# Two-layer graph network with segment mean, layer normalisation and segment maximum

A Trainium2 kernel in raw Bass, and a series of changes to it. Each change is traced through the code, then its result is given.

The kernel runs as four blocks over 100352 padded edges, in 196 tiles of 512, and 50 blocks of 128 nodes. The first block projects `x` into `a_t` and `bb_t` and prepares masks from the edge lists; the second fetches those rows per tile, scans along the edges and stores to `sum_t`. The third runs the node update of the first layer as a pipeline through `staged`: Pool gathers, the tensor engine transposes and multiplies, the scalar engine copies out of PSUM, and the vector engine does the mean, the residual and the normalisation on two slots per buffer. The fourth gathers `p_t` per tile, scans for a maximum into `max_t`, and forms the output per node block, either beside the tiles or after them according to `late`. Within a block every cross-engine order comes from a counting semaphore, and each wait names the count that the producers must have reached.

## The inputs

The reference program's inputs, by name, type and shape:

~~~text
x: float32 [6250, 128]
src: int32 [100000]
dst: int32 [100000]
edge_weight: float32 [100000]
L0_gnn_Wm1: float32 [256, 256]
L0_gnn_bm1: float32 [256]
L0_gnn_Wm2: float32 [256, 256]
L0_gnn_bm2: float32 [256]
L0_gnn_Wm3: float32 [256, 128]
L0_gnn_bm3: float32 [128]
L0_gnn_Wn1: float32 [256, 256]
L0_gnn_bn1: float32 [256]
L0_gnn_Wn2: float32 [256, 128]
L0_gnn_bn2: float32 [128]
L1_gnn_Wm: float32 [257, 128]
L1_gnn_bm: float32 [128]
L1_gnn_W1: float32 [256, 128]
L1_gnn_b1: float32 [128]
L1_gnn_W2: float32 [128, 128]
L1_gnn_b2: float32 [128]
~~~

## The kernel

This version passes the check below. Parts that the changes do not touch are left out, as marked.

~~~python
from contextlib import ExitStack
import numpy as np
import concourse.bass as bass
from concourse import mybir
from concourse.alu_op_type import AluOpType as ALU
F32 = mybir.dt.float32
F32R = mybir.dt.float32r
BF16 = mybir.dt.bfloat16
I32 = mybir.dt.int32
ACT = mybir.ActivationFunctionType
N, E, D, H = 6250, 100000, 128, 256
P = 128
T = 512
G = T // P
U = 4
IT = -(-E // (T * U))
TILES = IT * U
EP = TILES * T
ROWS = EP // P
NB = -(-N // P)
NB += NB % 2
NP = NB * P
FAR = float(NP)
RESTART = -3.0e38
EPS = 1e-5
AHEAD = 2
LATE = sum(1 for _ in range(U + AHEAD, EP // T, U))
WIN = 64
SPAN_ROWS = EP // (2 * T)
def at_least(eng, sem, value):
    if isinstance(value, int) and value <= 0:
        return
    eng.wait_ge(sem, value)
def over(eng, body, count):
    body(0)
    with eng.Fori(1, count - 1) as i:
        body(i)
    body(count - 1)
def staged(eng, body, stages):
    lead = (stages + 3) // 2
    pairs = (NB + stages - 1 + 1) // 2
    full = NB // 2
    def pair(j, fixed):
        for u in range(2):
            k = 2 * j + u
            live = [not fixed or 0 <= k - s < NB for s in range(stages)]
            if any(live):
                body(k, u, live)
    for j in range(lead):
        pair(j, True)
    with eng.Fori(lead, full) as j:
        pair(j, False)
    for j in range(full, pairs):
        pair(j, True)
def col(t, i):
    return t[:, bass.ds(i, 1)] if not isinstance(i, int) else t[:, i:i + 1]
def rows(t, i, n=P):
    return t[n * i:n * i + n, :] if isinstance(i, int) else t[bass.ds(i * n, n), :]
def program(nc, d):
    ctx = ExitStack()
    with ctx:
        def sb(name, shape, dt=F32):
            return ctx.enter_context(nc.sbuf_tensor(name, shape, dt))
        def sem(name):
            return ctx.enter_context(nc.semaphore(name))
        def dram(name, shape, dt=F32):
            return nc.dram_tensor(name, shape, dt, kind="Internal").ap()
# ... lines 68 to 95 left out
        b2 = sb("b2", [P, D])
        eps = sb("eps", [P, 1])
        node = sb("node", [P, NB])
        node_i = sb("node_i", [P, NB], I32)
        in_win, in_high = sb("in_win", [P, 1]), sb("in_high", [P, 1])
        tile_first = sb("tile_first", [1, TILES], I32)
        span = sb("span", [1, 1], I32)
        late = sb("late", [1, 1], I32)
        src = sb("src", [P, ROWS], I32)
        dst = sb("dst", [P, ROWS], I32)
        cnt = sb("cnt", [P, NB + 1])
        last_i, last = sb("last_i", [P, ROWS], I32), sb("last", [P, ROWS])
        tiles_le = sb("tiles_le", [P, NB])
        fine = sb("fine", [P, NB])
        flag = sb("flag", [P, NB])
        rcp = sb("rcp", [P, NB])
        end_f = sb("end_f", [P, NB + 2])
        idx = sb("idx", [P, 2], I32)
        s_turn, s_aggr = sem("pool_turn"), sem("dve_aggr")
        bank = [ctx.enter_context(nc.psum_tensor(f"bank{i}", [P, 512], F32)) for i in range(8)]
        with ExitStack() as sx:
            def tmp(name, shape, dt=F32):
                return sx.enter_context(nc.sbuf_tensor(name, shape, dt))
            W = EP // P
            cur_i, prev_i = tmp("cur_i", [P, W], I32), tmp("prev_i", [P, W], I32)
            cur, prev = tmp("cur", [P, W]), tmp("prev", [P, W])
            keep, pen = tmp("keep", [P, W], BF16), tmp("pen", [P, W], BF16)
            two_i, two = tmp("two_i", [SPAN_ROWS, 2 * T], I32), tmp("two", [SPAN_ROWS, 2 * T])
            rel = tmp("rel", [SPAN_ROWS, 2 * T], BF16)
            tile_last = tmp("tile_last", [1, TILES], I32)
            first_f, tile_last_f = tmp("first_f", [1, TILES]), tmp("tile_last_f", [1, TILES])
            spans, widest = tmp("spans", [1, TILES]), tmp("widest", [1, 1])
            trails, latest, late_f = tmp("trails", [1, LATE]), tmp("latest", [1, 1]), tmp("late_f", [1, 1])
            C, IN = 5, NB // 10
            xb, xt = tmp("xb", [P, 2 * C, D]), tmp("xt", [P, 2, P])
            a_s, b_s = tmp("a_s", [P, 2 * C, H]), tmp("b_s", [P, 2, H])
            bb_s = tmp("bb_s", [P, 2 * C, 2, H], F32R)
# ... lines 133 to 142 left out
            def _(pool):
                pool.memset(diag[:, :], 0.0).then_inc(s_diag, 1)
                pool.wait_ge(s_diag, 1)
                pool.affine_select(out=diag[:, :], in_=diag[:, :], compare_op=ALU.not_equal, fill=1.0, base=1,
                                   pattern=[[-1, 2 * P]], channel_multiplier=1).then_inc(s_diag, 1)
                pool.iota(node_i[:, :], pattern=[[P, NB]], base=0, channel_multiplier=1).then_inc(s_iota, 1)
                loads = [
                    (cur_i[:, :], d["dst_cur"].rearrange("(p c) -> p c", p=P)),
# ... lines 151 to 156 left out
                for out, in_ in loads:
                    pool.dma_start(out, in_).then_inc(s_edges, 16)
                weights = [(t[:, :, :], d[name].rearrange("(a p) n -> p a n", p=P)) for name, t in (
                    ("L0_gnn_Wm2", wm2), ("L0_gnn_Wm3", wm3), ("L0_gnn_Wn1", wn1), ("L0_gnn_Wn2", wn2),
# ... lines 161 to 168 left out
                for out, in_ in weights:
                    pool.dma_start(out, in_).then_inc(s_w, 16)
                pool.wait_ge(s_mask, 2)
                pool.dma_start(keep_t.rearrange("(p c) -> p c", p=P), keep[:, :]).then_inc(s_mask_st, 16)
                pool.dma_start(pen_t.rearrange("(p c) -> p c", p=P), pen[:, :]).then_inc(s_mask_st, 16)
                pool.wait_ge(s_rel, 2)
                pool.dma_start(rel_t.rearrange("(p c) -> p c", c=2 * T), rel[:, :]).then_inc(s_mask_st, 16)
                pool.wait_ge(s_mask_st, 48)
                pool.wait_ge(s_w, 16 * len(weights))
            @block.sync
            def _(sp):
                sp.dma_start(wm1[:, :].rearrange("p (a n) -> p a n", a=2),
                             d["L0_gnn_Wm1"].rearrange("(a p) n -> p a n", p=P)).then_inc(s_wm1, 16)
                def chunk(t, i, h):
                    first = (i * 2 + h) * C * P
                    return t[bass.ds(first, C * P), :].rearrange("(c p) f -> p c f", p=P)
                for h in range(2):
                    sp.dma_start(xb[:, C * h:C * h + C, :], chunk(d["x"], 0, h)).then_inc(s_x[h], 16)
                sp.dma_start(bm1[:, :], d["L0_gnn_bm1"].partition_broadcast(P)).then_inc(s_bm1, 16)
                def body(i):
                    for h in range(2):
                        here, done = slice(C * h, C * h + C), i * 2 * C + C * h + C
                        if not past(i, 0, 2 * C):
                            nxt = chunk(d["x"], i + 1, h)
                            sp.wait_ge(s_xt_ps, done)
                            sp.dma_start(xb[:, here, :], nxt).then_inc(s_x[h], 16)
                        ra, rb = chunk(a_t, i, h), chunk(bb_t, i, h)
                        sp.wait_ge(s_a, done)
                        sp.dma_start(ra, a_s[:, here, :]).then_inc(s_ast[h], 16)
                        sp.wait_ge(s_bl, done)
                        sp.dma_start(rb, bb_s[:, here, :, :].rearrange("p c a f -> p c (a f)").bitcast(F32)).then_inc(s_bst[h], 16)
                over(sp, body, IN)
                for h in range(2):
                    sp.wait_ge(s_ast[h], 16 * IN)
                    sp.wait_ge(s_bst[h], 16 * IN)
            @block.tensor
            def _(pe):
                pe.wait_ge(s_diag, 2)
                pe.wait_ge(s_wm1, 16)
                def turn(i, b, s):
                    pe.wait_ge(s_x[s // C], i * 16 + 16)
                    at_least(pe, s_xt, b - 1)
                    pe.transpose(bank[s % 2][:, 0:P], xb[:, s, :], ident).then_inc(s_xt_ps, 1)
                turn(0, 0, 0)
                def body(i):
                    for s in range(2 * C):
                        b = i * 2 * C + s
                        if not past(i, s, 1):
                            turn(i + (s + 1) // (2 * C), b + 1, (s + 1) % (2 * C))
                        pe.wait_ge(s_xt, b + 1)
                        at_least(pe, s_a, b - 1)
                        pe.matmul(bank[2 + s % 2][:, 0:H], xt[:, s % 2, :], wm1[:, 0:H], start=True, stop=True)
                        at_least(pe, s_b, b - 1)
                        pe.matmul(bank[4 + s % 2][:, 0:H], xt[:, s % 2, :], wm1[:, H:2 * H], start=True, stop=True).then_inc(s_ab_ps, 1)
                over(pe, body, IN)
            @block.scalar
            def _(act):
                def turned(b, s):
                    at_least(act, s_ab_ps, b - 1)
                    act.wait_ge(s_xt_ps, b + 1)
                    act.copy(xt[:, s % 2, :], bank[s % 2][:, 0:P]).then_inc(s_xt, 1)
                def high(b, s):
                    act.wait_ge(s_b, b + 1)
                    act.copy(bb_s[:, s, 0, :], b_s[:, s % 2, :]).then_inc(s_bh, 1)
                turned(0, 0)
                def body(i):
                    for s in range(2 * C):
                        b = i * 2 * C + s
                        if not past(i, s, 1):
                            turned(b + 1, (s + 1) % (2 * C))
                        if s % C == 0:
                            at_least(act, s_ast[s // C], i * 16)
                        act.wait_ge(s_ab_ps, b + 1)
                        act.copy(a_s[:, s, :], bank[2 + s % 2][:, 0:H]).then_inc(s_a, 1)
                        if s % C == 1:
                            at_least(act, s_bst[s // C], i * 16)
                        if not (isinstance(b, int) and b == 0):
                            high(b - 1, (s - 1) % (2 * C))
                over(act, body, IN)
                high(NB - 1, 2 * C - 1)
            @block.vector
            def _(dve):
                dve.memset(eps[:, :], EPS)
                dve.memset(cnt[:, 0:1], 0.0)
                dve.memset(end_f[:, NB:NB + 2], 0.0)
                dve.wait_ge(s_edges, 6 * 16)
                dve.tensor_copy(cur[:, :], cur_i[:, :])
                dve.tensor_copy(prev[:, :], prev_i[:, :])
                dve.tensor_copy(two[:, :], two_i[:, :])
                dve.tensor_copy(first_f[:, :], tile_first[:, :])
                dve.tensor_copy(tile_last_f[:, :], tile_last[:, :])
                dve.tensor_copy(last[:, :], last_i[:, :])
                dve.wait_ge(s_iota, 1)
                dve.tensor_copy(node[:, :], node_i[:, :]).then_inc(s_cast, 1)
                dve.wait_ge(s_cast, 1)
                dve.tensor_tensor(keep[:, :], cur[:, :], prev[:, :], ALU.is_equal).then_inc(s_mask, 1)
                for c in range(2):
                    dve.tensor_scalar(rel[:, T * c:T * c + T], two[:, T * c:T * c + T], two[:, T * c:T * c + 1],
                                      None, ALU.subtract).then_inc(s_rel, 1)
                dve.wait_ge(s_mask, 1)
                dve.tensor_scalar(pen[:, :], keep[:, :], -RESTART, RESTART, ALU.mult, ALU.add).then_inc(s_mask, 1)
                def low(b, s):
                    dve.wait_ge(s_bh, b + 1)
                    dve.tensor_tensor(bb_s[:, s, 1, :], b_s[:, s % 2, :], bb_s[:, s, 0, :].bitcast(F32),
                                      ALU.subtract).then_inc(s_bl, 1)
                dve.wait_ge(s_bm1, 16)
                def body(i):
                    for s in range(2 * C):
                        b = i * 2 * C + s
                        dve.wait_ge(s_ab_ps, b + 1)
                        at_least(dve, s_bl, b - 1)
                        dve.tensor_tensor(b_s[:, s % 2, :], bank[4 + s % 2][:, 0:H], bm1[:, :], ALU.add).then_inc(s_b, 1)
                        if s % C == 1:
                            at_least(dve, s_bst[s // C], i * 16)
                        if not (isinstance(b, int) and b == 0):
                            low(b - 1, (s - 1) % (2 * C))
                over(dve, body, IN)
                low(NB - 1, 2 * C - 1)
                dve.tensor_scalar(in_high[:, :], node[:, 0:1], float(WIN), float(WIN), ALU.is_ge, ALU.mult).then_inc(s_span, 1)
                dve.tensor_tensor(spans[:, :], tile_last_f[:, :], first_f[:, :], ALU.subtract).then_inc(s_span, 1)
                dve.wait_ge(s_span, 2)
                dve.tensor_tensor(in_win[:, :], node[:, 0:1], in_high[:, :], ALU.subtract)
                dve.reduce_max(widest[:, :], spans[:, :], mybir.AxisListType.X).then_inc(s_span, 1)
                dve.wait_ge(s_span, 3)
                dve.tensor_copy(span[:, :], widest[:, :])
                dve.tensor_tensor(trails[:, :], node[0:1, 1:LATE + 1], first_f[:, U + AHEAD:TILES:U],
                                  ALU.subtract).then_inc(s_span, 1)
                dve.wait_ge(s_span, 4)
                dve.reduce_max(latest[:, :], trails[:, :], mybir.AxisListType.X).then_inc(s_span, 1)
                dve.wait_ge(s_span, 5)
                dve.tensor_scalar(late_f[:, :], latest[:, :], 0.0, None, ALU.max).then_inc(s_span, 1)
                dve.wait_ge(s_span, 6)
                dve.tensor_copy(late[:, :], late_f[:, :])
                dve.wait_ge(s_w, 16 * 17)
                dve.tensor_copy(wm2_hi[:, :, :], wm2[:, :, :]).then_inc(s_wm2, 1)
                dve.wait_ge(s_wm2, 1)
                dve.tensor_tensor(wm2_lo[:, :, :], wm2[:, :, :], wm2_hi[:, :, :].bitcast(F32), ALU.subtract)
        with ExitStack() as sx:
            def tmp(name, shape, dt=F32):
                return sx.enter_context(nc.sbuf_tensor(name, shape, dt))
# ... lines 309 to 343 left out
            def _(pool):
                def fetch_row(b):
                    pool.wait_ge(s_row_idx, b + 1)
                    at_least(pool, s_rowf, b)
                    pool.sem_inc(s_turn, 1)
                    pool.indirect_dma_start(row_i[:, :], None, d["dst_rows"], bass.IndirectOffsetOnAxis(
                        ap=row_idx[:, :], axis=0)).then_inc(s_row, 16)
                def gathers(both):
                    def body(i):
                        for s in range(U):
                            if s == 2:
                                fetch_row(i)
                            t = i * U + s
                            pool.wait_ge(s_idx, t + 1)
                            at_least(pool, s_pre, 2 * t - 2 * U + 2)
                            pool.sem_inc(s_turn, 1)
                            for j in range(G):
                                pool.indirect_dma_start(ga[:, s, j, :], None, a_t, bass.IndirectOffsetOnAxis(
                                    ap=ia[:, s, j:j + 1], axis=0)).then_inc(s_g[s], 16)
                                if both:
                                    pool.indirect_dma_start(gb[:, s, j, :], None, bb_t, bass.IndirectOffsetOnAxis(
                                        ap=ib[:, s, j:j + 1], axis=0)).then_inc(s_g[s], 16)
                    return lambda: over(pool, body, IT)
                either(pool, gathers(False), gathers(True))
                for b in range(IT, NB):
                    fetch_row(b)
            @block.sync
            def _(sp):
                def window(base, s):
                    for part in range(2):
                        sp.dma_start(win[WIN * part:WIN * part + WIN, s, :].bitcast(F32),
                                     bb_t[bass.ds(base, WIN), H * part:H * part + H]).then_inc(s_win[s], 16)
                def loads(short):
                    def run():
                        for s in range(U):
                            sp.dma_start(keep[:, s, :], keep_t[T * s:T * s + T].partition_broadcast(P)).then_inc(s_keep[s], 16)
                            if short:
                                sp.dma_start(rel[:, s, :], rel_t[T * s:T * s + T].partition_broadcast(P)).then_inc(s_rel[s], 16)
                                window(sp.value_load(tile_first[0:1, s:s + 1], min_val=0, max_val=N - 1), s)
                        def body(i):
                            for s in range(U):
                                t = i * U + s
                                if not ends(i, s, U):
                                    nxt = t + U
                                    kr = keep_t[bass.ds(nxt * T, T)].partition_broadcast(P)
                                    if short:
                                        rr = rel_t[bass.ds(nxt * T, T)].partition_broadcast(P)
                                        base = sp.value_load(tile_first[0:1, bass.ds(nxt, 1)], min_val=0, max_val=N - 1)
                                        sp.wait_ge(s_pre, 2 * t + 2)
                                        sp.dma_start(rel[:, s, :], rr).then_inc(s_rel[s], 16)
                                        window(base, s)
                                    sp.wait_ge(s_scan, 2 * t + 2)
                                    sp.dma_start(keep[:, s, :], kr).then_inc(s_keep[s], 16)
                                out = sum_t[bass.ds(t * T, T), :].rearrange("(j p) f -> p j f", p=P)
                                sp.wait_ge(s_out, 2 * t + 2)
                                sp.dma_start(out, rowed[:, s % 2, :, :]).then_inc(s_st[s % 2], 16)
                        over(sp, body, IT)
                    return run
                either(sp, loads(True), loads(False))
                for q in range(2):
                    sp.wait_ge(s_st[q], TILES // 2 * 16)
# ... lines 405 to 462 left out
                        def body(i):
                            for s in range(U):
                                t = i * U + s
                                if not ends(i, s, 1):
                                    pre_of(t + 1, (s + 1) % U)
                                layer2(t, s)
                                if not (isinstance(t, int) and t == 0):
                                    transpose_out(t - 1, (s - 1) % U)
# ... lines 471 to 505 left out
                        def body(i):
                            for s in range(U):
                                t = i * U + s
                                if not ends(i, s, 1):
                                    relu1(t + 1, (s + 1) % U)
                                relu2(t, s)
                                if not (isinstance(t, int) and t == 0):
                                    copy_out(t - 1, (s - 1) % U)
# ... lines 514 to 563 left out
                        def body(i):
                            for s in range(U):
                                t = i * U + s
                                if short and not ends(i, s, 1):
                                    low_part(t + 1, (s + 1) % U)
                                if short and not ends(i, s, 2):
                                    selection(i + (s + 2) // U, t + 2, (s + 2) % U)
                                scans(t, i, s)
                                if s == 0:
                                    coarse(i + 1)
                                if s == 1:
                                    fine_count(i)
                                if not ends(i, s, U):
                                    nxt = (i * U + U + s) * G
                                    dve.tensor_scalar(ia[:, s, :], src[:, bass.ds(nxt, G)], 1.0, None, ALU.mult)
                                    dve.tensor_scalar(ib[:, s, :], dst[:, bass.ds(nxt, G)], 1.0, None, ALU.mult).then_inc(s_idx, 1)
# ... lines 580 to 598 left out
        with ExitStack() as sx:
            def tmp(name, shape, dt=F32):
                return sx.enter_context(nc.sbuf_tensor(name, shape, dt))
# ... lines 602 to 619 left out
            (s_ht_ps, s_ht, s_m_ps, s_bf, s_agg, s_at_ps, s_at, s_h_ps, s_hn, s_u_ps, s_y1, s_y, s_st6, s_mv,
             s_sd, s_rs, s_z, s_zt_ps, s_zt, s_p_ps, s_p) = (sem("n1_" + x) for x in (
                 "ht_ps ht m_ps bf agg at_ps at h_ps hn u_ps y1 y st6 mv sd rs z zt_ps zt p_ps p").split())
            def loads(b, q, each=16):
                return each * ((b - q) // 2 + 1) if isinstance(b, int) else (each // 2) * (b - q) + each
            block = sx.enter_context(nc.Block())
            S = 8
            @block.gpsimd
            def _(pool):
                def step(k, u, live):
                    if live[0]:
                        pool.wait_ge(s_idx, k + 1)
                        at_least(pool, s_ht_ps, k - 1)
                        pool.sem_inc(s_turn, 1)
                        pool.indirect_dma_start(hg[:, u, :], None, sum_t, bass.IndirectOffsetOnAxis(
                            ap=idx[:, u:u + 1], axis=0)).then_inc(s_g[u], 16)
                staged(pool, step, 1)
            @block.sync
            def _(sp):
                def step(k, u, live):
                    v = 1 - u
                    if live[1]:
                        b = k - 1
                        r = rows(d["x"], b)
                        at_least(sp, s_at_ps, b - 1)
                        sp.dma_start(xa[:, v, :], r).then_inc(s_xa[v], 16)
                    if live[3]:
                        b = k - 3
                        r = rows(d["x"], b)
                        at_least(sp, s_y1, b - 1)
                        sp.dma_start(xr[:, v, :], r).then_inc(s_xr[v], 16)
                    if live[6]:
                        b = k - 6
                        r = rows(z_t, b)
                        sp.wait_ge(s_z, b + 1)
                        sp.dma_start(r, z[:, u, :]).then_inc(s_zst[u], 16)
                    if live[8]:
                        b = k - 8
                        r = rows(p_t, b)
                        sp.wait_ge(s_p, b + 1)
                        sp.dma_start(r, pr[:, u, :]).then_inc(s_pst[u], 16)
                staged(sp, step, 9)
                for q in range(2):
                    sp.wait_ge(s_zst[q], NB // 2 * 16)
                    sp.wait_ge(s_pst[q], NB // 2 * 16)
            @block.tensor
            def _(pe):
                def step(k, u, live):
                    v = 1 - u
                    if live[0]:
                        pe.wait_ge(s_g[u], loads(k, u))
                        at_least(pe, s_ht, k)
                        for h in range(2):
                            last = pe.transpose(bank[0][:, P * h:P * h + P], hg[:, u, P * h:P * h + P], ident)
                        last.then_inc(s_ht_ps, 1)
                    if live[1]:
                        b = k - 1
                        pe.wait_ge(s_ht, b + 1)
                        at_least(pe, s_agg, b)
                        for h in range(2):
                            last = pe.matmul(bank[1][:, 0:D], ht[:, v, P * h:P * h + P], wm3[:, h, :],
                                             start=(h == 0), stop=(h == 1))
                        last.then_inc(s_m_ps, 1)
                    if live[2]:
                        b = k - 2
                        pe.wait_ge(s_agg, b + 1)
                        pe.wait_ge(s_xa[u], loads(b, u))
                        at_least(pe, s_at, b)
                        pe.transpose(bank[2][:, 0:P], xa[:, u, :], ident)
                        pe.transpose(bank[2][:, P:2 * P], agg[:, u, :], ident).then_inc(s_at_ps, 1)
                    if live[3]:
                        b = k - 3
                        pe.wait_ge(s_at, b + 1)
                        at_least(pe, s_hn, 2 * b)
                        for m in range(2):
                            for h in range(2):
                                last = pe.matmul(bank[3][:, P * m:P * m + P], wn1[:, h, P * m:P * m + P],
                                                 at[:, v, P * h:P * h + P], start=(m == 0 and h == 0), stop=(m == 1 and h == 1))
                        last.then_inc(s_h_ps, 1)
                    if live[4]:
                        b = k - 4
                        pe.wait_ge(s_hn, 2 * b + 2)
                        at_least(pe, s_y, b)
                        for h in range(2):
                            last = pe.matmul(bank[4][:, 0:D], hn[:, u, P * h:P * h + P], wn2[:, h, :],
                                             start=(h == 0), stop=(h == 1))
                        last.then_inc(s_u_ps, 1)
                    if live[6]:
                        b = k - 6
                        pe.wait_ge(s_z, b + 1)
                        at_least(pe, s_zt, b)
                        pe.transpose(bank[5][:, 0:P], z[:, u, :], ident).then_inc(s_zt_ps, 1)
                    if live[7]:
                        b = k - 7
                        pe.wait_ge(s_zt, b + 1)
                        at_least(pe, s_p, b)
                        pe.matmul(bank[6][:, 0:D], zt[:, v, :], wd_s[:, 1, :], start=True, stop=True).then_inc(s_p_ps, 1)
                staged(pe, step, S)
            @block.scalar
            def _(act):
                def step(k, u, live):
                    v = 1 - u
                    if live[0]:
                        act.wait_ge(s_ht_ps, k + 1)
                        at_least(act, s_m_ps, k - 1)
                        act.copy(ht[:, u, :], bank[0][:, 0:H]).then_inc(s_ht, 1)
                    if live[2]:
                        b = k - 2
                        act.wait_ge(s_at_ps, b + 1)
                        at_least(act, s_h_ps, b - 1)
                        act.copy(at[:, u, :], bank[2][:, 0:2 * D]).then_inc(s_at, 1)
                    if live[3]:
                        b = k - 3
                        act.wait_ge(s_h_ps, b + 1)
                        at_least(act, s_u_ps, b - 1)
                        for m in range(2):
                            act.activation(hn[:, v, P * m:P * m + P], bank[3][:, P * m:P * m + P], ACT.Relu,
                                           bias=bn1[:, m:m + 1]).then_inc(s_hn, 1)
                    if live[5]:
                        b = k - 5
                        act.wait_ge(s_mv, b + 1)
                        at_least(act, s_rs, b - 1)
                        act.activation(sd[:, v:v + 1], mv[:, v, 1:2], ACT.Sqrt, bias=eps[:, :]).then_inc(s_sd, 1)
                    if live[6]:
                        b = k - 6
                        act.wait_ge(s_zt_ps, b + 1)
                        at_least(act, s_p_ps, b - 1)
                        act.copy(zt[:, u, :], bank[5][:, 0:P]).then_inc(s_zt, 1)
                    if live[7]:
                        b = k - 7
                        act.wait_ge(s_p_ps, b + 1)
                        at_least(act, s_pst[v], loads(b, v) - 16)
                        act.copy(pr[:, v, :], bank[6][:, 0:D]).then_inc(s_p, 1)
                staged(act, step, S)
            @block.vector
            def _(dve):
                def step(k, u, live):
                    v = 1 - u
                    if live[0]:
                        dve.wait_ge(s_g[u], loads(k, u))
                        dve.tensor_scalar(idx[:, u:u + 1], col(end_f, k + 2), 1.0, None, ALU.mult).then_inc(s_idx, 1)
                    if live[2]:
                        b = k - 2
                        at_least(dve, s_agg, b - 1)
                        dve.tensor_scalar(bf[:, u, :], bm3[:, :], col(flag, b), None, ALU.mult).then_inc(s_bf, 1)
                        dve.wait_ge(s_m_ps, b + 1)
                        dve.wait_ge(s_bf, b + 1)
                        at_least(dve, s_at_ps, b - 1)
                        dve.scalar_tensor_tensor(agg[:, u, :], bank[1][:, 0:D], col(rcp, b), bf[:, u, :],
                                                 ALU.mult, ALU.add).then_inc(s_agg, 1)
                    if live[5]:
                        b = k - 5
                        dve.wait_ge(s_xr[v], loads(b, v))
                        at_least(dve, s_y, b - 1)
                        dve.scalar_tensor_tensor(y1[:, v, :], xr[:, v, :], 2.0, bn2[:, :], ALU.mult, ALU.add).then_inc(s_y1, 1)
                        dve.wait_ge(s_u_ps, b + 1)
                        dve.wait_ge(s_y1, b + 1)
                        at_least(dve, s_z, b - 1)
                        dve.tensor_tensor(y[:, v, :], bank[4][:, 0:D], y1[:, v, :], ALU.add).then_inc(s_y, 1)
                        dve.wait_ge(s_y, b + 1)
                        dve.bn_stats(st6[:, v, :], y[:, v, :]).then_inc(s_st6, 1)
                        dve.wait_ge(s_st6, b + 1)
                        at_least(dve, s_sd, b - 1)
                        dve.sem_inc(s_aggr, 1)
                        dve.bn_aggr(mv[:, v, :], st6[:, v, :]).then_inc(s_mv, 1)
                    if live[6]:
                        b = k - 6
                        dve.wait_ge(s_sd, b + 1)
                        dve.reciprocal(rs[:, u:u + 1], sd[:, u:u + 1]).then_inc(s_rs, 1)
                        dve.wait_ge(s_rs, b + 1)
                        at_least(dve, s_zst[u], loads(b, u) - 16)
                        at_least(dve, s_zt_ps, b - 1)
                        dve.tensor_scalar(z[:, u, :], y[:, u, :], mv[:, u, 0:1], rs[:, u:u + 1],
                                          ALU.subtract, ALU.mult).then_inc(s_z, 1)
                for u in range(2):
                    dve.tensor_scalar(idx[:, u:u + 1], end_f[:, u:u + 1], 1.0, None, ALU.mult).then_inc(s_idx, 1)
                staged(dve, step, S)
        with ExitStack() as sx:
            def tmp(name, shape, dt=F32):
                return sx.enter_context(nc.sbuf_tensor(name, shape, dt))
            ia = tmp("ia1", [P, U, G], I32)
            gp = tmp("gp", [P, U, G, D])
            pen = tmp("pen1", [P, U, T], BF16)
            wt = tmp("wt", [1, U, T])
            sc = tmp("sc1", [P, 2, T])
            rowed = tmp("rowed1", [P, 2, G, D])
            s_idx = sem("l1_idx")
            s_g = [sem(f"l1_gather{s}") for s in range(U)]
            s_pen = [sem(f"l1_pen{s}") for s in range(U)]
            s_wt = [sem(f"l1_wt{s}") for s in range(U)]
            s_st = [sem(f"l1_store{s}") for s in range(2)]
            s_pre, s_scan, s_out_ps, s_out, s_zero = sem("l1_pre"), sem("l1_scan"), sem("l1_out_ps"), sem("l1_out"), sem("l1_zero")
            pre, back = bank[0:2], bank[2:4]
            mg, za = tmp("mg", [P, D]), tmp("za", [P, D])
# ... lines 814 to 824 left out
            OLDEST = 4
            PEEL = OLDEST + 1
            def due(i, ago):
                return not isinstance(i, int) or 0 <= i - ago < NB
            def layer(eng, step):
                def iterate(count, tiles, blocks):
                    def body(i):
                        for s in range(U):
                            step(i, s, tiles, blocks)
# ... lines 834 to 841 left out
                            step(i, s, False, True)
                trail = eng.value_load(late[0:1, 0:1], min_val=0, max_val=N)
                with eng.If(trail < 1):
                    iterate(IT, True, True)
                    remaining(IT)
                with eng.Else():
                    iterate(IT, True, False)
                    iterate(NB, False, True)
                    remaining(NB)
            def final(i):
                return isinstance(i, int) and i == IT - 1
            block = sx.enter_context(nc.Block())
            @block.gpsimd
            def _(pool):
                def step(i, s, tiles, blocks):
                    t = i * U + s
                    if blocks and s == 1 and due(i, 3):
                        k = i - 3
                        for q in range(2):
                            pool.wait_ge(s_st[q], (k + 1) * (U // 2 * 16) + AHEAD // 2 * 16 if tiles else TILES // 2 * 16)
                        pool.wait_ge(s_last, k + 1)
                        at_least(pool, s_m1, k)
                        pool.sem_inc(s_turn, 1)
                        pool.indirect_dma_start(mg[:, :], None, max_t, bass.IndirectOffsetOnAxis(
                            ap=idx[:, 0:1], axis=0)).then_inc(s_mg, 16)
                    if tiles:
                        pool.wait_ge(s_idx, t + 1)
                        at_least(pool, s_pre, t - U + 1)
                        pool.sem_inc(s_turn, 1)
                        for j in range(G):
                            pool.indirect_dma_start(gp[:, s, j, :], None, p_t, bass.IndirectOffsetOnAxis(
                                ap=ia[:, s, j:j + 1], axis=0)).then_inc(s_g[s], 16)
                layer(pool, step)
            @block.sync
            def _(sp):
                for s in range(U):
                    sp.dma_start(pen[:, s, :], pen_t[s * T:s * T + T].partition_broadcast(P)).then_inc(s_pen[s], 16)
                    sp.dma_start(wt[:, s, :], d["edge_weight"][:, s * T:s * T + T]).then_inc(s_wt[s], 16)
                def step(i, s, tiles, blocks):
                    t = i * U + s
                    if tiles:
                        out = max_t[bass.ds(t * T, T), :].rearrange("(j p) f -> p j f", p=P)
                        sp.wait_ge(s_out, t + 1)
                        sp.dma_start(out, rowed[:, s % 2, :, :]).then_inc(s_st[s % 2], 16)
                        if not final(i):
                            nxt = t * T + U * T
                            a, w = pen_t[bass.ds(nxt, T)].partition_broadcast(P), d["edge_weight"][:, bass.ds(nxt, T)]
                            sp.wait_ge(s_scan, t + 1)
                            sp.dma_start(pen[:, s, :], a).then_inc(s_pen[s], 16)
                            sp.dma_start(wt[:, s, :], w).then_inc(s_wt[s], 16)
                    if blocks and s == 2 and due(i, 4):
                        k = i - 4
                        r = rows(d["out"], k)
                        sp.wait_ge(s_o, k + 1)
                        sp.dma_start(r, o[:, :]).then_inc(s_ost, 16)
                    if blocks and s == 3 and due(i, 1):
                        k = i - 1
                        r = rows(z_t, k)
                        at_least(sp, s_zt_ps, k)
                        at_least(sp, s_y1, k)
                        sp.dma_start(za[:, :], r).then_inc(s_za, 16)
                layer(sp, step)
                for q in range(2):
                    sp.wait_ge(s_st[q], TILES // 2 * 16)
                sp.wait_ge(s_ost, NB * 16)
            @block.tensor
            def _(pe):
                def message(t, s):
# ... lines 910 to 912 left out
                    pe.matmul(pre[q][:, :], ww[:, :], wt[:, s, :], start=True, stop=False)
                    pe.wait_ge(s_g[s], (t - s) * 16 + 64)
                    for j in range(G):
                        last = pe.matmul(pre[q][:, P * j:P * j + P], gp[:, s, j, :], ident, is_transpose=True,
                                         start=False, stop=(j == G - 1))
                    last.then_inc(s_pre, 1)
                def transpose_out(t, s):
                    q = s % 2
                    pe.wait_ge(s_scan, t + 1)
                    at_least(pe, s_out, t - 1)
                    for j in range(G):
                        last = pe.transpose(back[q][:, P * j:P * j + P], sc[:, q, P * j:P * j + P], ident)
                    last.then_inc(s_out_ps, 1)
                def step(i, s, tiles, blocks):
                    t = i * U + s
                    if tiles:
# ... lines 929 to 963 left out
            def _(act):
                def step(i, s, tiles, blocks):
                    t, q = i * U + s, s % 2
                    if blocks and s == 0 and due(i, 4):
                        k = i - 4
                        act.wait_ge(s_mv, k + 1)
                        at_least(act, s_rs, k)
                        act.activation(sd[:, :], mv[:, 1:2], ACT.Sqrt, bias=eps[:, :]).then_inc(s_sd, 1)
                    if blocks and s == 2 and due(i, 3):
                        k = i - 3
                        act.wait_ge(s_at_ps, k + 1)
                        at_least(act, s_h_ps, k)
                        act.copy(at[:, :], b_turn[:, P:2 * P]).then_inc(s_at, 1)
                    if blocks and s == 3 and due(i, 3):
                        k = i - 3
                        act.wait_ge(s_h_ps, k + 1)
                        at_least(act, s_u_ps, k)
                        act.activation(hn[:, :], b_h[:, 0:P], ACT.Relu, bias=b1[:, :]).then_inc(s_hn, 1)
                    if blocks and s == 3 and due(i, 2):
                        k = i - 2
                        act.wait_ge(s_zt_ps, k + 1)
                        at_least(act, s_q_ps, 2 * k)
                        act.copy(zt[:, :], b_turn[:, 0:P]).then_inc(s_zt, 1)
                    if tiles:
                        act.wait_ge(s_out_ps, t + 1)
                        at_least(act, s_st[q], ((t - q) // 2 * 16) if isinstance(t, int) else (t - q) * 8)
                        act.copy(rowed[:, q, :, :].rearrange("p j f -> p (j f)"), back[q][:, :]).then_inc(s_out, 1)
                layer(act, step)
# ... lines 992 to 1048 left out
WEIGHTS = ["L0_gnn_Wm1", "L0_gnn_bm1", "L0_gnn_Wm2", "L0_gnn_bm2", "L0_gnn_Wm3", "L0_gnn_bm3", "L0_gnn_Wn1",
           "L0_gnn_bn1", "L0_gnn_Wn2", "L0_gnn_bn2", "L1_gnn_Wm", "L1_gnn_bm", "L1_gnn_W1", "L1_gnn_b1",
           "L1_gnn_W2", "L1_gnn_b2"]
def kernel(**inputs):
# ... lines 1053 to 1084 left out
    for name, a in arrays.items():
        feed[f"in_{name}"] = a
        d[name] = nc.dram_tensor(f"in_{name}", a.shape, _mybir.dt.from_np(a.dtype), kind="ExternalInput").ap()
    d["out"] = nc.dram_tensor("out_rows", (NP, D), F32, kind="ExternalOutput").ap()
# ... lines 1089 to 1092 left out
~~~

## The check

Each version is built for the chip and then run in the instruction-level simulator with its race detector on. The run must end, and the outputs must be finite and agree with the reference within bounds. A version can fail by a data race (a PSUM bank conflict among them), a semaphore race, a deadlock, NaN or inf, wrong values, a read of memory that it has not written, or a refusal by the build. The simulator fills memory that was never written with NaN and refuses most reads of bytes that still belong to an earlier tile.

## Change 1, to the kernel above

~~~diff
--- before.py
+++ after.py
@@ -111,7 +111,7 @@
         rcp = sb("rcp", [P, NB])
         end_f = sb("end_f", [P, NB + 2])
         idx = sb("idx", [P, 2], I32)
-        s_turn, s_aggr = sem("pool_turn"), sem("dve_aggr")
+        s_turn, s_aggr, s_act_turn = sem("pool_turn"), sem("dve_aggr"), sem("act_turn")
         bank = [ctx.enter_context(nc.psum_tensor(f"bank{i}", [P, 512], F32)) for i in range(8)]
         with ExitStack() as sx:
             def tmp(name, shape, dt=F32):
@@ -723,6 +723,8 @@
                         act.wait_ge(s_ht_ps, k + 1)
                         at_least(act, s_m_ps, k - 1)
                         act.copy(ht[:, u, :], bank[0][:, 0:H]).then_inc(s_ht, 1)
+                        act.sem_inc(s_act_turn, 1)
+                        act.copy(idx[:, u:u + 1], col(end_f, k + 2)).then_inc(s_idx, 1)
                     if live[2]:
                         b = k - 2
                         act.wait_ge(s_at_ps, b + 1)
@@ -750,14 +752,13 @@
                         act.wait_ge(s_p_ps, b + 1)
                         at_least(act, s_pst[v], loads(b, v) - 16)
                         act.copy(pr[:, v, :], bank[6][:, 0:D]).then_inc(s_p, 1)
+                for u in range(2):
+                    act.copy(idx[:, u:u + 1], end_f[:, u:u + 1]).then_inc(s_idx, 1)
                 staged(act, step, S)
             @block.vector
             def _(dve):
                 def step(k, u, live):
                     v = 1 - u
-                    if live[0]:
-                        dve.wait_ge(s_g[u], loads(k, u))
-                        dve.tensor_scalar(idx[:, u:u + 1], col(end_f, k + 2), 1.0, None, ALU.mult).then_inc(s_idx, 1)
                     if live[2]:
                         b = k - 2
                         at_least(dve, s_agg, b - 1)
@@ -791,8 +792,6 @@
                         at_least(dve, s_zt_ps, b - 1)
                         dve.tensor_scalar(z[:, u, :], y[:, u, :], mv[:, u, 0:1], rs[:, u:u + 1],
                                           ALU.subtract, ALU.mult).then_inc(s_z, 1)
-                for u in range(2):
-                    dve.tensor_scalar(idx[:, u:u + 1], end_f[:, u:u + 1], 1.0, None, ALU.mult).then_inc(s_idx, 1)
                 staged(dve, step, S)
         with ExitStack() as sx:
             def tmp(name, shape, dt=F32):
~~~

The change moves the writes of `idx` from `end_f`, both the first two and the one in each step, from the vector engine to the scalar engine, where the step's copy follows the `ht` copy. Two things are to be checked: whether `idx[:, u:u + 1]` is rewritten only after the gather that reads it has finished, and whether `s_idx` reaches `k + 1` only once block `k`'s indices are in `idx`.

The gather of block `k` reads `idx[:, u:u + 1]` and adds 16 to `s_g[u]` when it ends. The tensor engine waits `pe.wait_ge(s_g[u], loads(k, u))` before transposing `hg[:, u, ...]`, and the second transpose brings `s_ht_ps` to `k + 1`. The scalar step waits `act.wait_ge(s_ht_ps, k + 1)`, and the `idx` copy stands behind that wait in the same queue. Gather `k` has finished when block `k + 2`'s indices replace its own.

Every increment of `s_idx` is now on the scalar engine: two before `staged(act, step, S)`, from columns 0 and 1 of `end_f`, then one per block `k`, from column `k + 2`. The Trainium skill's page on PSUM calls that queue strict FIFO and says an attached increment fires on completion, so a count of `k + 1` means that column `k` is in place.

Gathers 0 and 1 need only the first two copies. Gather `k` after them needs the copy of step `k - 2`, which waits on gather `k - 2`, so no circle forms. The last column read is 51, inside the 52 of `end_f`.

Verdict: it passes the check.

Result: the version passed the check.

## Change 2, on top of change 1

~~~diff
--- before.py
+++ after.py
@@ -752,8 +752,6 @@
                         act.wait_ge(s_p_ps, b + 1)
                         at_least(act, s_pst[v], loads(b, v) - 16)
                         act.copy(pr[:, v, :], bank[6][:, 0:D]).then_inc(s_p, 1)
-                for u in range(2):
-                    act.copy(idx[:, u:u + 1], end_f[:, u:u + 1]).then_inc(s_idx, 1)
                 staged(act, step, S)
             @block.vector
             def _(dve):
@@ -792,6 +790,8 @@
                         at_least(dve, s_zt_ps, b - 1)
                         dve.tensor_scalar(z[:, u, :], y[:, u, :], mv[:, u, 0:1], rs[:, u:u + 1],
                                           ALU.subtract, ALU.mult).then_inc(s_z, 1)
+                for u in range(2):
+                    dve.tensor_scalar(idx[:, u:u + 1], end_f[:, u:u + 1], 1.0, None, ALU.mult).then_inc(s_idx, 1)
                 staged(dve, step, S)
         with ExitStack() as sx:
             def tmp(name, shape, dt=F32):
~~~

The change moves the first two writes of `idx` back to the vector engine, while the scalar engine keeps the copy into `idx` in each step. Two things are to be checked: whether `s_idx` at `k + 1` implies that `idx[:, u:u + 1]` holds block `k`'s indices, and whether the scalar engine's copy into each `idx` column is ordered after the vector engine's first write there.

The vector engine's two writes take `s_idx` to 1 and 2. Gather 0 waits for 1 and gather 1 for 2; gather 1's other wait, `at_least(pool, s_ht_ps, k - 1)`, is for 0 and emits nothing. The scalar engine's step 0 adds its own 1 behind a wait for `s_ht_ps` at 1, which follows gather 0 and therefore only the vector engine's first write.

No line orders that scalar increment after the vector engine's second write or after Pool's wait for 2. If the second write is late, the first write and the scalar copy already make 2. Pool passes, and gather 1 reads `idx[:, 1:2]` before block 1's index is there. The count does not say which engine made it, which is a semaphore race on `s_idx`.

Column 0 is ordered: vector write, wait for 1, gather 0, transpose, scalar copy. Column 1 is not. Its scalar copy follows gather 1, whose wait for 2 does not prove the vector engine's second write. The fault is first met at the scalar engine's step 0 increment.

Verdict: it fails with a semaphore race.

Result: the version failed with a semaphore race.

~~~text
SemaphoreRace: Activation (I-5147) increments semaphore 165:n1_idx from 2 to 3 and is not ordered after Pool (I-4526)'s wait for it >= 2, which can be met by DVE (I-5430) (incremented it to 2) and also by this update: on hardware the wait may pass after either.
~~~

## Change 3, to the kernel above

~~~diff
--- before.py
+++ after.py
@@ -762,6 +762,13 @@
                         b = k - 2
                         at_least(dve, s_agg, b - 1)
                         dve.tensor_scalar(bf[:, u, :], bm3[:, :], col(flag, b), None, ALU.mult).then_inc(s_bf, 1)
+                    if live[5]:
+                        b = k - 5
+                        dve.wait_ge(s_xr[v], loads(b, v))
+                        at_least(dve, s_y, b - 1)
+                        dve.scalar_tensor_tensor(y1[:, v, :], xr[:, v, :], 2.0, bn2[:, :], ALU.mult, ALU.add).then_inc(s_y1, 1)
+                    if live[2]:
+                        b = k - 2
                         dve.wait_ge(s_m_ps, b + 1)
                         dve.wait_ge(s_bf, b + 1)
                         at_least(dve, s_at_ps, b - 1)
@@ -769,9 +776,6 @@
                                                  ALU.mult, ALU.add).then_inc(s_agg, 1)
                     if live[5]:
                         b = k - 5
-                        dve.wait_ge(s_xr[v], loads(b, v))
-                        at_least(dve, s_y, b - 1)
-                        dve.scalar_tensor_tensor(y1[:, v, :], xr[:, v, :], 2.0, bn2[:, :], ALU.mult, ALU.add).then_inc(s_y1, 1)
                         dve.wait_ge(s_u_ps, b + 1)
                         dve.wait_ge(s_y1, b + 1)
                         at_least(dve, s_z, b - 1)
~~~

The change issues the vector engine's `y1` computation for block `k - 5` between the `bf` and `agg` instructions of block `k - 2`. Two things are to be checked: whether the `xr` load behind `s_xr[v]` can complete without the `agg` that now follows that wait, and whether `y1[:, v, :]` is overwritten only after the `y` addition of two blocks earlier has read it.

In step `k` the moved wait wants the `xr` load of block `k - 5`, which the sync engine issues in its step `k - 2`. Ahead of it there stands `at_least(sp, s_at_ps, b - 1)` with `b = k - 3`, a count of `k - 4`; the tensor engine reaches it after `s_agg` is at `k - 4`, the `agg` of block `k - 5`, from vector step `k - 3`. The load's own wait is for `s_y1` at `k - 6`, from vector step `k - 2`. The sync step before it waits for `s_z` at `k - 8`, from vector step `k - 3`, and for `s_p` at `k - 10`, from scalar step `k - 4`. The `agg` that now follows the wait belongs to block `k - 2`, so the load arrives without it.

`y1` has two slots, and `v` is the parity of block `b = k - 5`, so the slot was last used by block `b - 2`. The line `at_least(dve, s_y, b - 1)` moved with the instruction. A count of `b - 1` means that the additions of blocks 0 to `b - 2` have completed, and each of them read its `y1` slot. The addition of block `b` still waits for `s_y1` at `b + 1`.

Verdict: it passes the check.

Result: the version passed the check.

## Change 4, on top of change 1

~~~diff
--- before.py
+++ after.py
@@ -251,22 +251,23 @@
                 dve.memset(eps[:, :], EPS)
                 dve.memset(cnt[:, 0:1], 0.0)
                 dve.memset(end_f[:, NB:NB + 2], 0.0)
-                dve.wait_ge(s_edges, 6 * 16)
-                dve.tensor_copy(cur[:, :], cur_i[:, :])
-                dve.tensor_copy(prev[:, :], prev_i[:, :])
-                dve.tensor_copy(two[:, :], two_i[:, :])
-                dve.tensor_copy(first_f[:, :], tile_first[:, :])
-                dve.tensor_copy(tile_last_f[:, :], tile_last[:, :])
-                dve.tensor_copy(last[:, :], last_i[:, :])
-                dve.wait_ge(s_iota, 1)
-                dve.tensor_copy(node[:, :], node_i[:, :]).then_inc(s_cast, 1)
-                dve.wait_ge(s_cast, 1)
-                dve.tensor_tensor(keep[:, :], cur[:, :], prev[:, :], ALU.is_equal).then_inc(s_mask, 1)
-                for c in range(2):
-                    dve.tensor_scalar(rel[:, T * c:T * c + T], two[:, T * c:T * c + T], two[:, T * c:T * c + 1],
-                                      None, ALU.subtract).then_inc(s_rel, 1)
-                dve.wait_ge(s_mask, 1)
-                dve.tensor_scalar(pen[:, :], keep[:, :], -RESTART, RESTART, ALU.mult, ALU.add).then_inc(s_mask, 1)
+                def masks():
+                    dve.wait_ge(s_edges, 6 * 16)
+                    dve.tensor_copy(cur[:, :], cur_i[:, :])
+                    dve.tensor_copy(prev[:, :], prev_i[:, :])
+                    dve.tensor_copy(two[:, :], two_i[:, :])
+                    dve.tensor_copy(first_f[:, :], tile_first[:, :])
+                    dve.tensor_copy(tile_last_f[:, :], tile_last[:, :])
+                    dve.tensor_copy(last[:, :], last_i[:, :])
+                    dve.wait_ge(s_iota, 1)
+                    dve.tensor_copy(node[:, :], node_i[:, :]).then_inc(s_cast, 1)
+                    dve.wait_ge(s_cast, 1)
+                    dve.tensor_tensor(keep[:, :], cur[:, :], prev[:, :], ALU.is_equal).then_inc(s_mask, 1)
+                    for c in range(2):
+                        dve.tensor_scalar(rel[:, T * c:T * c + T], two[:, T * c:T * c + T], two[:, T * c:T * c + 1],
+                                          None, ALU.subtract).then_inc(s_rel, 1)
+                    dve.wait_ge(s_mask, 1)
+                    dve.tensor_scalar(pen[:, :], keep[:, :], -RESTART, RESTART, ALU.mult, ALU.add).then_inc(s_mask, 1)
                 def low(b, s):
                     dve.wait_ge(s_bh, b + 1)
                     dve.tensor_tensor(bb_s[:, s, 1, :], b_s[:, s % 2, :], bb_s[:, s, 0, :].bitcast(F32),
@@ -282,7 +283,11 @@
                             at_least(dve, s_bst[s // C], i * 16)
                         if not (isinstance(b, int) and b == 0):
                             low(b - 1, (s - 1) % (2 * C))
-                over(dve, body, IN)
+                body(0)
+                masks()
+                with dve.Fori(1, IN - 1) as i:
+                    body(i)
+                body(IN - 1)
                 low(NB - 1, 2 * C - 1)
                 dve.tensor_scalar(in_high[:, :], node[:, 0:1], float(WIN), float(WIN), ALU.is_ge, ALU.mult).then_inc(s_span, 1)
                 dve.tensor_tensor(spans[:, :], tile_last_f[:, :], first_f[:, :], ALU.subtract).then_inc(s_span, 1)
@@ -763,6 +768,13 @@
                         b = k - 2
                         at_least(dve, s_agg, b - 1)
                         dve.tensor_scalar(bf[:, u, :], bm3[:, :], col(flag, b), None, ALU.mult).then_inc(s_bf, 1)
+                    if live[5]:
+                        b = k - 5
+                        dve.wait_ge(s_xr[v], loads(b, v))
+                        at_least(dve, s_y, b - 1)
+                        dve.scalar_tensor_tensor(y1[:, v, :], xr[:, v, :], 2.0, bn2[:, :], ALU.mult, ALU.add).then_inc(s_y1, 1)
+                    if live[2]:
+                        b = k - 2
                         dve.wait_ge(s_m_ps, b + 1)
                         dve.wait_ge(s_bf, b + 1)
                         at_least(dve, s_at_ps, b - 1)
@@ -770,28 +782,32 @@
                                                  ALU.mult, ALU.add).then_inc(s_agg, 1)
                     if live[5]:
                         b = k - 5
-                        dve.wait_ge(s_xr[v], loads(b, v))
-                        at_least(dve, s_y, b - 1)
-                        dve.scalar_tensor_tensor(y1[:, v, :], xr[:, v, :], 2.0, bn2[:, :], ALU.mult, ALU.add).then_inc(s_y1, 1)
                         dve.wait_ge(s_u_ps, b + 1)
                         dve.wait_ge(s_y1, b + 1)
                         at_least(dve, s_z, b - 1)
                         dve.tensor_tensor(y[:, v, :], bank[4][:, 0:D], y1[:, v, :], ALU.add).then_inc(s_y, 1)
-                        dve.wait_ge(s_y, b + 1)
-                        dve.bn_stats(st6[:, v, :], y[:, v, :]).then_inc(s_st6, 1)
-                        dve.wait_ge(s_st6, b + 1)
-                        at_least(dve, s_sd, b - 1)
-                        dve.sem_inc(s_aggr, 1)
-                        dve.bn_aggr(mv[:, v, :], st6[:, v, :]).then_inc(s_mv, 1)
                     if live[6]:
                         b = k - 6
                         dve.wait_ge(s_sd, b + 1)
                         dve.reciprocal(rs[:, u:u + 1], sd[:, u:u + 1]).then_inc(s_rs, 1)
+                    if live[5]:
+                        b = k - 5
+                        dve.wait_ge(s_y, b + 1)
+                        dve.bn_stats(st6[:, v, :], y[:, v, :]).then_inc(s_st6, 1)
+                    if live[6]:
+                        b = k - 6
                         dve.wait_ge(s_rs, b + 1)
                         at_least(dve, s_zst[u], loads(b, u) - 16)
                         at_least(dve, s_zt_ps, b - 1)
                         dve.tensor_scalar(z[:, u, :], y[:, u, :], mv[:, u, 0:1], rs[:, u:u + 1],
                                           ALU.subtract, ALU.mult).then_inc(s_z, 1)
+                    if live[5]:
+                        b = k - 5
+                        dve.wait_ge(s_st6, b + 1)
+                        at_least(dve, s_sd, b - 1)
+                        at_least(dve, s_z, b - 1)
+                        dve.sem_inc(s_aggr, 1)
+                        dve.bn_aggr(mv[:, v, :], st6[:, v, :]).then_inc(s_mv, 1)
                 staged(dve, step, S)
         with ExitStack() as sx:
             def tmp(name, shape, dt=F32):
~~~

The change runs the mask preparation as `masks()` after `body(0)`, and interleaves the vector engine's `y1`, `bn_stats` and `bn_aggr` with the `agg`, `reciprocal` and `z` of other blocks. Two things are to be checked: whether everything `body(0)` waits on can arrive before `masks()` runs, and whether `bn_aggr` overwrites `mv[:, v, :]` only after the `Sqrt` and `z` that read its earlier contents.

`body(0)` waits on `s_ab_ps`, `s_bl` and `s_bh`; its waits on `s_bst` are for 0. `s_bl` is raised by the vector engine's own `low`; the other counts come from the tensor engine, which needs `s_diag`, `s_wm1`, `s_x`, `s_xt`, `s_a` and `s_b`, and from scalar copies fed by the same loop. Pool raises `s_diag` before its first wait on `s_mask`, and the loads of `x` and `wm1` are on the sync queue. Nothing in that ring needs a mask, and Pool's waits for `s_mask` and `s_rel` are met once `masks()` runs. `node` and `first_f` are first read after the loop.

`bn_aggr` of block `b` writes slot `b % 2` of `mv`, last used by block `b - 2`. Its waits for `s_sd` and `s_z` at `b - 1` cover that block's `Sqrt` and `z`; both are from step `k - 1` or earlier, so they can be met. The `z` issued just before it reads the other slot. `bn_stats` overwrites `st6` behind the `reciprocal` of block `b - 1`, whose wait on `s_sd` follows that block's `bn_aggr`, so the older `bn_aggr` has read its slot. The moved `y1` needs an `xr` load and an `s_y` count that rest on vector steps up to `k - 2`, not on the `agg` that now follows it.

Verdict: it passes the check.

Result: the version passed the check.

## Change 5, on top of change 4

~~~diff
--- before.py
+++ after.py
@@ -768,13 +768,6 @@
                         b = k - 2
                         at_least(dve, s_agg, b - 1)
                         dve.tensor_scalar(bf[:, u, :], bm3[:, :], col(flag, b), None, ALU.mult).then_inc(s_bf, 1)
-                    if live[5]:
-                        b = k - 5
-                        dve.wait_ge(s_xr[v], loads(b, v))
-                        at_least(dve, s_y, b - 1)
-                        dve.scalar_tensor_tensor(y1[:, v, :], xr[:, v, :], 2.0, bn2[:, :], ALU.mult, ALU.add).then_inc(s_y1, 1)
-                    if live[2]:
-                        b = k - 2
                         dve.wait_ge(s_m_ps, b + 1)
                         dve.wait_ge(s_bf, b + 1)
                         at_least(dve, s_at_ps, b - 1)
@@ -782,6 +775,9 @@
                                                  ALU.mult, ALU.add).then_inc(s_agg, 1)
                     if live[5]:
                         b = k - 5
+                        dve.wait_ge(s_xr[v], loads(b, v))
+                        at_least(dve, s_y, b - 1)
+                        dve.scalar_tensor_tensor(y1[:, v, :], xr[:, v, :], 2.0, bn2[:, :], ALU.mult, ALU.add).then_inc(s_y1, 1)
                         dve.wait_ge(s_u_ps, b + 1)
                         dve.wait_ge(s_y1, b + 1)
                         at_least(dve, s_z, b - 1)
@@ -872,8 +868,13 @@
                     t = i * U + s
                     if blocks and s == 1 and due(i, 3):
                         k = i - 3
+                        stored = TILES // 2 * 16
+                        if tiles:
+                            stored = (k + 1) * (U // 2 * 16) + AHEAD // 2 * 16
+                        elif isinstance(k, int) and k >= IT - 3:
+                            stored = min(stored, (k + 1) * (U // 2 * 16) + AHEAD // 2 * 16)
                         for q in range(2):
-                            pool.wait_ge(s_st[q], (k + 1) * (U // 2 * 16) + AHEAD // 2 * 16 if tiles else TILES // 2 * 16)
+                            pool.wait_ge(s_st[q], stored)
                         pool.wait_ge(s_last, k + 1)
                         at_least(pool, s_m1, k)
                         pool.sem_inc(s_turn, 1)
~~~

The change returns `y1` to its place after `agg`, and lets Pool wait for a smaller `s_st` count, `stored`, in steps without tiles where `k` is an integer of at least `IT - 3`. Two things are to be checked: whether `stored` covers every `max_t` row block `k` gathers in both branches of `layer`, and whether `y1` still gets its `xr` load and a free slot.

With tiles, `stored` is `(k + 1) * 32 + 16`: `2k + 3` stores per parity, tiles 0 to `4k + 5`. The `trail < 1` branch means 128j less `first_f` of tile `4j + 2` is at most 0 for j from 1 to 48. With edges in destination order, tile `4k + 6` then starts at node `128(k + 1)` or later, so block `k` has no row past tile `4k + 5`. Blocks 46 and 47 wait for 1520 and 1552 on that ground; 48 and 49 take `TILES // 2 * 16`, 1568. The scalar engine's wait on `s_st[q]` keeps one store per parity in flight, so a count names its stores.

In the `Else` branch that bound is missing. There block 0 has `k` below `IT - 3`, 46, and waits for 1568. `s_st` never falls, so every later block gathers after all 196 stores.

`y1` of block `k - 5` needs the `xr` load of sync step `k - 2`, whose waits rest on the `agg` of block `k - 5` and `y1` of block `k - 7`. `at_least(dve, s_y, b - 1)` covers the addition that read its slot.

Verdict: it passes the check.

Result: the version passed the check.

## Change 6, on top of change 4

~~~diff
--- before.py
+++ after.py
@@ -283,11 +283,7 @@
                             at_least(dve, s_bst[s // C], i * 16)
                         if not (isinstance(b, int) and b == 0):
                             low(b - 1, (s - 1) % (2 * C))
-                body(0)
-                masks()
-                with dve.Fori(1, IN - 1) as i:
-                    body(i)
-                body(IN - 1)
+                over(dve, body, IN)
                 low(NB - 1, 2 * C - 1)
                 dve.tensor_scalar(in_high[:, :], node[:, 0:1], float(WIN), float(WIN), ALU.is_ge, ALU.mult).then_inc(s_span, 1)
                 dve.tensor_tensor(spans[:, :], tile_last_f[:, :], first_f[:, :], ALU.subtract).then_inc(s_span, 1)
@@ -728,8 +724,6 @@
                         act.wait_ge(s_ht_ps, k + 1)
                         at_least(act, s_m_ps, k - 1)
                         act.copy(ht[:, u, :], bank[0][:, 0:H]).then_inc(s_ht, 1)
-                        act.sem_inc(s_act_turn, 1)
-                        act.copy(idx[:, u:u + 1], col(end_f, k + 2)).then_inc(s_idx, 1)
                     if live[2]:
                         b = k - 2
                         act.wait_ge(s_at_ps, b + 1)
@@ -872,8 +866,13 @@
                     t = i * U + s
                     if blocks and s == 1 and due(i, 3):
                         k = i - 3
+                        stored = TILES // 2 * 16
+                        if tiles:
+                            stored = (k + 1) * (U // 2 * 16) + AHEAD // 2 * 16
+                        elif isinstance(k, int) and k >= IT - 3:
+                            stored = min(stored, (k + 1) * (U // 2 * 16) + AHEAD // 2 * 16)
                         for q in range(2):
-                            pool.wait_ge(s_st[q], (k + 1) * (U // 2 * 16) + AHEAD // 2 * 16 if tiles else TILES // 2 * 16)
+                            pool.wait_ge(s_st[q], stored)
                         pool.wait_ge(s_last, k + 1)
                         at_least(pool, s_m1, k)
                         pool.sem_inc(s_turn, 1)
~~~

The change replaces the first phase's split vector loop with `over(dve, body, IN)`, drops the scalar step's copy into `idx`, and computes Pool's `s_st` wait through `stored`. Two things are to be checked: whether `masks()` runs so that `s_mask` and `s_rel` reach the counts Pool waits for, and whether `s_idx` reaches `k + 1` with block `k`'s indices in `idx` for every gather.

`masks()` stays defined inside the vector block, but its only call stood between `body(0)` and the loop, and `over(dve, body, IN)` calls `body` alone. The copies to `cur`, `prev`, `first_f`, `last` and `node`, and the increments of `s_cast`, `s_mask` and `s_rel`, are all inside it. Pool therefore stops at `pool.wait_ge(s_mask, 2)`.

The vector engine does not stop there. Its 50 blocks wait on `s_ab_ps`, `s_bl`, `s_bh` and `s_bst`, which need `s_diag` from Pool's earlier lines and nothing later from it. After `low(NB - 1, 2 * C - 1)` comes `dve.tensor_scalar(in_high[:, :], node[:, 0:1], ...)`. The copy from `node_i` never ran, so this reads bytes of `node` that were never written, and the run ends there. Without that refusal the line would take whatever the bytes hold, and Pool would hang.

The third block has its own fault. With the scalar step's copy gone, `s_idx` stops at 2, the two copies before `staged`, while gather 2 waits for 3. It is not reached, because Pool never leaves the first block.

Verdict: it reads memory that it has not written, or goes out of bounds.

Result: the version read memory that it had not written, or went out of bounds.

~~~text
RuntimeError: Attempt to read data for sbuf tensor node (id: 27) accessed memory that's uninitialized
~~~
